# A change to a kernel

A Trainium2 kernel in Tile. Each change is traced through the code before it is run; then its result is given, and at the end why.

## The inputs

From the reference program:

~~~python
kernel_name = 'mk_pixart_resid_d1_seqx_r4_b2ca75'
~~~

The reference program's inputs, by name, type and shape:

~~~text
x: float32 [2, 1024, 256]
cond_1024: float32 [2, 256]
ctx_1024: float32 [2, 77, 256]
L0_xcond_attn1_wq: float32 [256, 1024]
L0_xcond_attn1_wk: float32 [256, 1024]
L0_xcond_attn1_wv: float32 [256, 1024]
L0_xcond_attn1_wo: float32 [1024, 256]
L0_xcond_attn1_bo: float32 [256]
L0_xcond_attn2_wq: float32 [256, 1024]
L0_xcond_attn2_wk: float32 [256, 1024]
L0_xcond_attn2_wv: float32 [256, 1024]
L0_xcond_attn2_wo: float32 [1024, 256]
L0_xcond_attn2_bo: float32 [256]
L0_xcond_ff_w1: float32 [256, 2048]
L0_xcond_ff_b1: float32 [2048]
L0_xcond_ff_w2: float32 [1024, 256]
L0_xcond_ff_b2: float32 [256]
L0_xcond_norm1_w: float32 [256, 512]
L0_xcond_norm1_b: float32 [512]
L0_xcond_norm2_w: float32 [256, 512]
L0_xcond_norm2_b: float32 [512]
L0_xcond_norm3_w: float32 [256, 512]
L0_xcond_norm3_b: float32 [512]
L0_ffn_w1: float32 [1024, 256]
L0_ffn_b1: float32 [1024]
L0_ffn_w2: float32 [256, 1024]
L0_ffn_b2: float32 [256]
~~~

## The kernel

This version passes the check below. Parts that the changes do not touch are left out, as marked.

~~~python
from contextlib import ExitStack
import concourse.bass as bass
import concourse.tile as tile
from concourse import mybir
from concourse.masks import make_identity
from concourse._compat import with_exitstack
FP = mybir.dt.float32
BF = mybir.dt.bfloat16
AF = mybir.ActivationFunctionType
ALU = mybir.AluOpType
AX = mybir.AxisListType
ET = mybir.EngineType
P = 128
B, S, D = 2, 1024, 256
CTX = 77
H, DH = 16, 64
NP = H // 2
INNER = H * DH
DFF = 4 * D
F = 1024
NT = B * S // P
TB = S // P
DC = D // P
EPS = 1e-5
QSCALE = 1.0 / DH ** 0.5
MAGIC = 12582912.0
@with_exitstack
def block_kernel(ctx: ExitStack, tc: tile.TileContext, a: dict, out: bass.AP):
    nc = tc.nc
    PSUM = bass.MemoryType.PSUM
    def g(name):
        return a["L0_" + name]
    ps2 = ctx.enter_context(tc.tile_pool(name="ps2", bufs=2, space=PSUM))
    small_banks = ExitStack()
    def small_pools():
        nonlocal small_banks
        small_banks = ctx.enter_context(ExitStack())
        return [
            small_banks.enter_context(tc.tile_pool(name=n, bufs=2, space=PSUM))
            for n in ("pst", "psa")
        ]
    pst, psa = small_pools()
    def two_banks(name):
        return ps2.tile([P, 1024], FP, tag="s", name=name)
    def bank_t(shape=(P, 512), dt=FP, name="t"):
        return pst.tile(list(shape), dt, tag="t", name=name)
# ... lines 47 to 137 stand in the diff
    def stats(src, blocks):
        n = len(blocks)
        st = small.tile([P, n, 6], FP, tag="st", name="st")
        mv = small.tile([P, n, 2], FP, tag="mv", name="mv")
        rstd = small.tile([P, n], FP, tag="rstd", name="rstd")
        for i, t in enumerate(blocks):
            nc.vector.bn_stats(st[:, i, :], src[:, t, :])
            nc.vector.bn_aggr(mv[:, i, :], st[:, i, :])
        nc.vector.tensor_scalar_add(rstd, mv[:, :, 1], EPS)
        rsqrt(rstd, rstd)
        return mv, rstd
    def normed(dst, src, mv, rstd, i):
        nc.vector.tensor_scalar(
            dst, src, mv[:, i, 0:1], rstd[:, i : i + 1], ALU.subtract, ALU.mult
        )
    def adaln(n, b, xnpool):
        blocks = list(range(b * TB, (b + 1) * TB))
        mv, rstd = stats(r_sb, blocks)
        hT = hpool.tile([P, DC, S], FP, tag="hT", name=f"h{n}T_{b}")
        for half in range(2):
            xn = xnpool.tile([P, 4, D], FP, tag="xn", name=f"xn_{n}_{b}_{half}")
            for i in range(4):
                k = 4 * half + i
                normed(xn[:, i, :], r_sb[:, blocks[k], :], mv, rstd, k)
            for c in range(DC):
                pt = bank_t(name="pt_ln")
                for i in range(4):
                    nc.tensor.transpose(
                        pt[:, i * P : (i + 1) * P], xn[:, i, c * P : (c + 1) * P], ident
                    )
                nc.scalar.activation(
                    hT[:, c, half * 512 : (half + 1) * 512],
                    pt,
                    AF.Identity,
                    bias=scsh[:, n, 1, c, b : b + 1],
                    scale=scsh[:, n, 0, c, b : b + 1],
                )
        return hT
# ... lines 176 to 213 stand in the diff
                )
            o = held[at][:, half * 512 : (half + 1) * 512]
            if which == "q":
                nc.scalar.mul(o, pp, QSCALE)
            else:
                nc.scalar.copy(o, pp)
        def values(b, grp, t):
            if t == 0:
                vs[b, grp] = p2.tile([P, TB, 2 * P], FP, tag="v", name="v")
            pp = piece_bank("pv1")
            for i in range(2):
                for c in range(DC):
# ... lines 226 to 232 stand in the diff
            nc.scalar.copy(
                vs[b, grp][:, t : t + 2, :], pp.rearrange("p (t d) -> p t d", d=256)
            )
        def back_to_tokens(b, grp, t):
            aT = aTs[b, grp]
            po = piece_bank("po")
            for i in range(2):
                for pp in range(2):
# ... lines 241 to 247 stand in the diff
            rv = r_sb[:, b * TB + t : b * TB + t + 2, :]
            nc.vector.tensor_tensor(rv, po.rearrange("p (t d) -> p t d", d=D), rv, ALU.add)
        def place(u):
            return u // (2 * NP), u // 2 % NP, u % 2
        def scores(u, kb):
            b, pair, qh = place(u)
            sc = two_banks("sc")
            for j in range(2):
                rows = slice(j * DH, (j + 1) * DH)
                nc.tensor.matmul(
                    sc[:, j * 512 : (j + 1) * 512],
                    lhsT=kTs[b, pair][rows, kb * P : (kb + 1) * P],
                    rhs=qTs[b, pair][rows, qh * 512 : (qh + 1) * 512],
                    start=True,
                    stop=True,
                )
            sT[u, kb] = p3.tile([P, 1024], FP, tag="sT", name="sT")
            return sc
        def running_max(u, kb, sc):
            if kb == 1:
                maccs[u] = p2.tile([P, 1024], FP, tag="macc", name="macc")
            if kb:
                old = sT[u, 0] if kb == 1 else maccs[u]
                nc.vector.tensor_tensor(maccs[u], old, sc, ALU.max)
        def max_transposed(u):
            mt = two_banks("mt")
            for i in range(8):
                at = slice(i * P, (i + 1) * P)
                nc.tensor.transpose(mt[:, at], maccs[u][:, at], ident)
            mcols[u] = small.tile([P, 8], FP, tag="mcol", name="mcol")
            nc.vector.tensor_reduce(
                mcols[u], mt.rearrange("q (n k) -> q n k", k=P), AX.X, ALU.max
            )
            del maccs[u]
        def max_everywhere(u):
            mbs[u] = psx.tile([P, 1024], FP, tag="mb", name="mb")
            for i in range(8):
                nc.tensor.transpose(
                    mbs[u][:, i * P : (i + 1) * P],
                    mcols[u][:, i : i + 1].to_broadcast([P, P]),
                    ident,
                )
        def shifted(u, kb):
            nc.vector.tensor_tensor(sT[u, kb], sT[u, kb], mbs[u], ALU.subtract)
# ... lines 292 to 297 stand in the diff
                old = sT[u, 0] if kb == 1 else paccs[u]
                nc.gpsimd.tensor_tensor(paccs[u], old, t, ALU.add)
        def times_v(u, kb):
            b, pair, qh = place(u)
            if kb == 0:
                pavs[u] = psx.tile([P, 512], FP, tag="av", name="pav")
            for j in range(2):
                at = pair % 2 * P + j * DH
                nc.tensor.matmul(
                    pavs[u][j * DH : (j + 1) * DH, :],
                    lhsT=vs[b, pair // 2][:, kb, at : at + DH],
                    rhs=sT[u, kb][:, j * 512 : (j + 1) * 512],
                    start=(kb == 0),
                    stop=(kb == TB - 1),
                )
            del sT[u, kb]
        def home(u):
            b, pair, qh = place(u)
            return aTs[b, pair // 2][:, pair % 2, qh * 512 : (qh + 1) * 512]
        def evacuated(u):
            b, pair, qh = place(u)
# ... lines 319 to 355 stand in the diff
                nc.scalar.copy(sT[v, kb], sc)
            v = slot // SLOTS - 1 if q else slot // SLOTS - 2
            old = [(v, 2 * ((q - 1) % SLOTS) + i) for i in range(2)] if 0 <= v < NU else []
            for at in old:
                shifted(*at)
                exponential(*at)
            for v, kb, sc in new:
                running_max(v, kb, sc)
# ... lines 364 to 384 stand in the diff
    wq2 = load_in("xcond_attn2_wq")
    wo2 = load_out("xcond_attn2_wo")
    ffw1 = []
    for c in range(DC):
        t = wring2.tile([P, 2 * DFF], FP, tag="w", name=f"ffw1_{c}")
        nc.sync.dma_start(out=t, in_=g("xcond_ff_w1")[c * P : (c + 1) * P, :])
        ffw1.append(t)
    ffw2 = wring2.tile([P, DFF // P, D], FP, tag="w", name="ffw2")
    nc.sync.dma_start(out=ffw2, in_=g("xcond_ff_w2").rearrange("(c p) n -> p c n", p=P))
    w1raw = wring.tile([P, F // P, D], FP, tag="w", name="w1raw")
    nc.sync.dma_start(out=w1raw, in_=g("ffn_w1").rearrange("(c p) d -> p c d", p=P))
    w2raw = wring.tile([P, DC, F], FP, tag="w", name="w2raw")
    nc.sync.dma_start(out=w2raw, in_=g("ffn_w2").rearrange("(c p) f -> p c f", p=P))
    h2T = []
    with tc.tile_pool(name="cross1", bufs=1) as c1, tc.tile_pool(name="cross2", bufs=2) as c2:
        cT = c1.tile([P, DC, B, CTX], FP, name="cT")
        for b in range(B):
            pt = bank_t(name="pt_c")
            for c in range(DC):
                nc.tensor.transpose(
                    pt[:, c * P : c * P + CTX], ctx_sb[:, b, c * P : (c + 1) * P], ident[:CTX, :CTX]
                )
            nc.vector.tensor_copy(
                cT[:, :, b, :], pt[:, : DC * P].rearrange("p (c k) -> p c k", k=P)[:, :, :CTX]
            )
        k2T = c1.tile([P, NP, B, CTX], FP, name="k2T")
        for pair in range(NP):
            pp = bank_a("pk2")
            for c in range(DC):
                nc.tensor.matmul(
                    pp[:, : B * CTX],
                    lhsT=wk2[:, c, pair * P : (pair + 1) * P],
                    rhs=cT[:, c, :, :].rearrange("p b k -> p (b k)"),
                    start=(c == 0),
                    stop=(c == DC - 1),
                )
            nc.vector.tensor_copy(
                k2T[:, pair, :, :].rearrange("p b k -> p (b k)"), pp[:, : B * CTX]
            )
        v2 = c1.tile([CTX, B, INNER], FP, name="v2")
        for b in range(B):
            for half in range(2):
                pp = bank_a("pv2")
                for c in range(DC):
                    nc.tensor.matmul(
                        pp[:CTX, :],
                        lhsT=cT[:, c, b, :],
                        rhs=wv2[:, c, half * 512 : (half + 1) * 512],
                        start=(c == 0),
                        stop=(c == DC - 1),
                    )
                nc.vector.tensor_copy(v2[:, b, half * 512 : (half + 1) * 512], pp[:CTX, :])
        for b in range(B):
            h2T.append(adaln(1, b, xnpool))
            add_row(r_sb, b, bo2)
        def cross_softmax(q2T, b, j, q0):
            rows = slice(j * DH, (j + 1) * DH)
            sc = two_banks("sc2")
            for pair in range(NP):
                nc.tensor.matmul(
                    sc[:, pair * P : pair * P + CTX],
                    lhsT=q2T[rows, pair, q0 : q0 + P],
                    rhs=k2T[rows, pair, b, :],
                    start=True,
                    stop=True,
                )
            sv = sc.rearrange("p (h k) -> p h k", k=P)[:, :, :CTX]
            m = small.tile([P, NP], FP, tag="m8", name="m8", bufs=3)
            nc.vector.tensor_reduce(m, sv, AX.X, ALU.max)
            pr = c2.tile([P, NP, CTX], FP, tag="pr2", name="pr2", bufs=3)
            nc.vector.tensor_tensor(
                pr, sv, m.unsqueeze(2).to_broadcast([P, NP, CTX]), ALU.subtract
            )
            nc.scalar.activation(pr, pr, AF.Exp)
            tot = small.tile([P, NP], FP, tag="t8", name="t8", bufs=3)
            nc.vector.tensor_reduce(tot, pr, AX.X, ALU.add)
            nc.vector.reciprocal(tot, tot)
            nc.gpsimd.tensor_tensor(
                pr, pr, tot.unsqueeze(2).to_broadcast([P, NP, CTX]), ALU.mult
            )
            return pr
        def cross_transposed(pr, pT, col):
            for half in range(2):
                pt = bank_t(name="pt_p2")
                for i in range(4):
                    nc.tensor.transpose(
                        pt[:CTX, i * P : (i + 1) * P], pr[:, 4 * half + i, :], ident
                    )
                nc.scalar.copy(
                    pT[:, 4 * half : 4 * half + 4, col : col + P],
                    pt[:CTX, :].rearrange("p (k q) -> p k q", q=P),
                )
        def cross_out(b, qh, pTs, aT):
            for pair in range(NP):
                pav = bank_a("pav2")
                for j in range(2):
                    at = pair * P + j * DH
                    nc.tensor.matmul(
                        pav[j * DH : (j + 1) * DH, :],
                        lhsT=v2[:, b, at : at + DH],
                        rhs=pTs[j][:, pair, :],
# ... lines 486 to 488 left out
                nc.vector.tensor_copy(aT[:, pair, :], pav)
            for t in range(0, 4, 2):
                po = bank_a("po2")
                for i in range(2):
                    for pair in range(NP):
                        nc.tensor.matmul(
                            po[:, i * D : (i + 1) * D],
                            lhsT=aT[:, pair, (t + i) * P : (t + i + 1) * P],
                            rhs=wo2[:, pair, :],
                            start=(pair == 0),
                            stop=(pair == NP - 1),
                        )
                at = b * TB + qh * 4 + t
                rv = r_sb[:, at : at + 2, :]
                nc.vector.tensor_tensor(
                    rv, po.rearrange("p (t d) -> p t d", d=D), rv, ALU.add
                )
        late = []
        for b in range(B):
            for qh in range(2):
                q2T = c1.tile([P, NP, 512], FP, tag="q2T", name="q2T")
                for pair in range(NP):
                    pp = bank_a("pq2")
                    for c in range(DC):
                        nc.tensor.matmul(
                            pp,
                            lhsT=wq2[:, c, pair * P : (pair + 1) * P],
                            rhs=h2T[b][:, c, qh * 512 : (qh + 1) * 512],
                            start=(c == 0),
                            stop=(c == DC - 1),
                        )
                    if pair % 2:
                        nc.scalar.mul(q2T[:, pair, :], pp, QSCALE)
                    else:
                        nc.vector.tensor_scalar_mul(q2T[:, pair, :], pp, QSCALE)
                aT = c1.tile([P, NP, 512], FP, tag="aT2", name="aT2")
                pTs = [
                    c2.tile([CTX, NP, 512], FP, tag="pT2", name=f"pT2_{j}") for j in range(2)
                ]
                for qb in range(4):
                    for j in range(2):
# ... lines 530 to 534 left out
                        late.append(step)
                        if len(late) > 2:
                            late.pop(0)()
# ... lines 538 to 540 left out
    for b in range(B):
        h3T.append(adaln(2, b, xnpool))
        add_row(r_sb, b, ffb2)
    w1T = fpool.tile([P, DC, F], BF, name="w1T")
    w2T = fpool.tile([P, F // P, D], BF, name="w2T")
    with tc.tile_pool(name="glu", bufs=2) as gp:
        def ternary(raw, name):
            flat = raw.rearrange("p c n -> p (c n)")
            part = small.tile([P, 1], FP, tag="wpart", name="wpart")
            nc.vector.tensor_reduce(part, flat, AX.X, ALU.add, apply_absolute_value=True)
            pm = bank_a("pm")
            nc.tensor.matmul(pm[:, 0:1], lhsT=ones, rhs=part, start=True, stop=True)
            sw = fpool.tile([P, 1], FP, name="sw_" + name)
            nc.vector.tensor_scalar(sw, pm[:, 0:1], 1.0 / (F * D), 1e-5, ALU.mult, ALU.max)
            inv = small.tile([P, 1], FP, tag="winv", name="winv")
            nc.vector.reciprocal(inv, sw)
            nc.vector.tensor_scalar(flat, flat, inv, 1.0, ALU.mult, ALU.min)
            nc.vector.tensor_scalar(flat, flat, -1.0, MAGIC, ALU.max, ALU.add)
            wq = gp.tile([P, F * D // P], BF, tag="wq", name="wq_" + name)
            nc.vector.tensor_scalar(wq, flat, MAGIC, None, ALU.subtract)
            return wq, sw
        wq, sw1 = ternary(w1raw, "w1")
        for c in range(DC):
            pt = bank_t((P, F // P, P), BF, "pt_w1")
            for f in range(F // P):
                at = f * D + c * P
                nc.tensor.transpose(pt[:, f, :], wq[:, at : at + P], ident_bf)
            nc.vector.tensor_copy(w1T[:, c, :], pt.rearrange("p f q -> p (f q)"))
        wq, sw2 = ternary(w2raw, "w2")
        for half in range(2):
            pt = bank_t((P, 4, D), BF, "pt_w2")
            for i in range(4):
                for c in range(DC):
                    at = c * F + (4 * half + i) * P
                    nc.tensor.transpose(pt[:, i, c * P : (c + 1) * P], wq[:, at : at + P], ident_bf)
            nc.vector.tensor_copy(w2T[:, 4 * half : 4 * half + 4, :], pt)
        def glu_out(t0, gT):
            for t in range(0, 4, 2):
                po = bank_a("po3")
                for i in range(2):
                    for f in range(DFF // P):
                        nc.tensor.matmul(
                            po[:, i * D : (i + 1) * D],
# ... lines 584 to 588 left out
                rv = r_sb[:, t0 + t : t0 + t + 2, :]
                xw = gp.tile([P, 2, D], FP, tag="xw", name="xw")
                nc.sync.dma_start(out=xw, in_=xv[:, t0 + t : t0 + t + 2, :])
                nc.vector.tensor_tensor(
                    rv, po.rearrange("p (t d) -> p t d", d=D), rv, ALU.add
                )
                nc.gpsimd.tensor_tensor(rv, xw, rv, ALU.add)
        last = None
        for b in range(B):
            for half in range(2):
                gT = gp.tile([P, DFF // P, 512], FP, tag="gT", name="gT")
                for f in range(DFF // P):
                    pu = two_banks("pu")
                    for k in range(2):
                        for c in range(DC):
                            at = k * DFF + f * P
                            nc.tensor.matmul(
                                pu[:, k * 512 : (k + 1) * 512],
                                lhsT=ffw1[c][:, at : at + P],
                                rhs=h3T[b][:, c, half * 512 : (half + 1) * 512],
                                start=(c == 0),
                                stop=(c == DC - 1),
                            )
                    ge = gp.tile([P, 512], FP, tag="ge", name="ge", bufs=3)
                    nc.scalar.activation(
                        ge, pu[:, 512:], AF.Gelu, bias=vecT[:, 20 + f : 21 + f]
                    )
                    nc.vector.scalar_tensor_tensor(
                        gT[:, f, :], pu[:, :512], vecT[:, 12 + f : 13 + f], ge, ALU.add, ALU.mult
# ... lines 618 to 620 left out
                last = (b * TB + half * 4, gT)
        glu_out(*last)
    mid_stack.close()
    x_sb = r_sb
    with tc.tile_pool(name="q1", bufs=1) as q1, tc.tile_pool(name="q2", bufs=2) as q2:
        def scales(ssq, am, width, sw, name):
            rms = q1.tile([P, NT], FP, name="rms_" + name)
            qs = q1.tile([P, NT], FP, name="qs_" + name)
            inv = q1.tile([P, NT], FP, name="inv_" + name)
            nc.vector.tensor_scalar(rms, ssq, 1.0 / width, EPS, ALU.mult, ALU.add)
            rsqrt(rms, rms)
            nc.vector.tensor_tensor(am, am, rms, ALU.mult)
            nc.vector.tensor_scalar_max(am, am, 1e-5)
            nc.vector.reciprocal(qs, am)
            nc.vector.tensor_scalar_mul(qs, qs, 127.0)
            nc.vector.tensor_scalar(inv, am, 1.0 / 127.0, sw, ALU.mult, ALU.mult)
            return rms, qs, inv
        def quantised_T(src, n, t, rms, qs):
            tmp = q2.tile([P, n * P], FP, tag=f"tmp{n}", name="tmp")
            nc.vector.tensor_scalar(
                tmp, src, rms[:, t : t + 1], qs[:, t : t + 1], ALU.mult, ALU.mult
# ... lines 642 to 644 left out
            nc.vector.tensor_scalar(
                qi.rearrange("p n q -> p (n q)"), tmp, MAGIC, MAGIC, ALU.add, ALU.subtract
            )
            pt = bank_t((P, n, P), BF, "pt_q")
            for i in range(n):
                nc.tensor.transpose(pt[:, i, :], qi[:, i, :], ident_bf)
            qT = q2.tile([P, n, P], BF, tag=f"qT{n}", name="qT")
            nc.scalar.copy(qT, pt)
            return qT
        ssq1 = q1.tile([P, NT], FP, name="ssq1")
        am1 = q1.tile([P, NT], FP, name="am1")
        ssq2 = q1.tile([P, NT], FP, name="ssq2")
        am2 = q1.tile([P, NT], FP, name="am2")
        hg = q1.tile([P, NT, F], FP, name="hg")
        def measure(src, width, ssq, am, t):
            sq = q1.tile([P, F], BF, tag="sq", name="sq")
            nc.scalar.activation(sq[:, :width], src, AF.Square, accum_out=ssq[:, t : t + 1])
            nc.vector.tensor_reduce(
                am[:, t : t + 1], src, AX.X, ALU.max, apply_absolute_value=True
            )
        z = q1.tile([P, NT, D], FP, name="z")
        mv, rstd = stats(x_sb, list(range(NT)))
        for t in range(NT):
            normed(z[:, t, :], x_sb[:, t, :], mv, rstd, t)
            measure(z[:, t, :], D, ssq1, am1, t)
        for b in range(B):
            add_row(x_sb, b, qb2)
        rms, qs, inv = scales(ssq1, am1, D, sw1, "1")
        nextT = quantised_T(z[:, 0, :], DC, 0, rms, qs)
        for t in range(NT):
            zT = nextT
            if t + 1 < NT:
                nextT = quantised_T(z[:, t + 1, :], DC, t + 1, rms, qs)
            pu = two_banks("pu1")
            for half in range(2):
                for c in range(DC):
                    nc.tensor.matmul(
                        pu[:, half * 512 : (half + 1) * 512],
                        lhsT=zT[:, c, :],
                        rhs=w1T[:, c, half * 512 : (half + 1) * 512],
                        start=(c == 0),
                        stop=(c == DC - 1),
                    )
            hv = hg[:, t, :]
            nc.vector.scalar_tensor_tensor(
                hv, pu, inv[:, t : t + 1], qb1, ALU.mult, ALU.add
            )
            nc.scalar.activation(hv, hv, AF.Gelu)
            measure(hv, F, ssq2, am2, t)
        rms, qs, inv = scales(ssq2, am2, F, sw2, "2")
        ov = out.rearrange("b (t p) d -> p (b t) d", p=P)
        nextT = quantised_T(hg[:, 0, :], F // P, 0, rms, qs)
        for t in range(NT):
            hqT = nextT
            if t + 1 < NT:
                nextT = quantised_T(hg[:, t + 1, :], F // P, t + 1, rms, qs)
            po = bank_a("po4")
            for f in range(F // P):
                nc.tensor.matmul(
                    po[:, :D],
# ... lines 705 to 707 left out
                    stop=(f == F // P - 1),
                )
            nc.vector.scalar_tensor_tensor(
                x_sb[:, t, :], po[:, :D], inv[:, t : t + 1], x_sb[:, t, :], ALU.mult, ALU.add
# ... lines 712 to 718 left out
_INS = (["x", "cond_1024", "ctx_1024"] + ["L0_xcond_" + n for n in _X]
        + ["L0_ffn_w1", "L0_ffn_b1", "L0_ffn_w2", "L0_ffn_b2"])
def kernel(**inputs):
# ... lines 722 to 734 left out
    o = nc.dram_tensor("out_0_dram", (B, S, D), FP, kind="ExternalOutput").ap()
# ... lines 736 to 739 left out
~~~

## The check

Each version is built for the chip and then run in the instruction-level simulator with its race detector on. The run must end, and the outputs must be finite and agree with the reference within bounds. A version can fail by a data race, a semaphore race, a deadlock, NaN or inf, wrong values, a read of memory that it has not written, or a refusal by the build. The simulator fills memory that was never written with NaN and refuses most reads of bytes that still belong to an earlier tile. Tile gives a tile its slot at its first write; tiles of one tag take their slots in the order in which the code first writes them, while other ready work may be reordered; a deadlock over slots is found when the kernel is built.

## Change 1, to the kernel above

~~~diff
--- before.py
+++ after.py
@@ -47,91 +47,22 @@
     def bank_a(name="acc"):
         return psa.tile([P, 512], FP, tag="a", name=name)
     const = ctx.enter_context(tc.tile_pool(name="const", bufs=1))
-    wring = ctx.enter_context(tc.tile_pool(name="wring", bufs=4))
     small = ctx.enter_context(tc.tile_pool(name="small", bufs=2))
     hpool = ctx.enter_context(tc.tile_pool(name="hT", bufs=2))
     r_sb = const.tile([P, NT, D], FP, name="r_sb")
     xv = a["x"].rearrange("b (t p) d -> p (b t) d", p=P)
-    x_stack = ExitStack()
-    xpool = x_stack.enter_context(tc.tile_pool(name="x0", bufs=1))
-    xnpool = x_stack.enter_context(tc.tile_pool(name="xn0", bufs=2))
-    x_in = xpool.tile([P, NT, D], FP, name="x_in")
-    for i in range(0, NT, 4):
-        nc.sync.dma_start(out=x_in[:, i : i + 4, :], in_=xv[:, i : i + 4, :])
-    NV = 32
-    start_stack = ExitStack()
     ident = const.tile([P, P], FP, name="ident")
     make_identity(nc, ident)
     ident_bf = const.tile([P, P], BF, name="ident_bf")
-    nc.vector.tensor_copy(ident_bf, ident)
     ones = const.tile([P, P], FP, name="ones")
     nc.gpsimd.memset(ones, 1.0)
+    NV = 32
     vecT = const.tile([P, NV], FP, name="vecT")
     scsh = const.tile([P, 3, 2, DC, B], FP, name="scsh")
-    start = start_stack.enter_context(tc.tile_pool(name="start", bufs=1))
-    vec = start.tile([NV, P], FP, name="vec")
-    for n in range(3):
-        nc.sync.dma_start(
-            out=vec[4 * n : 4 * n + 4, :],
-            in_=g(f"xcond_norm{n + 1}_b").rearrange("(o p) -> o p", p=P),
-        )
-    nc.sync.dma_start(out=vec[12:28, :], in_=g("xcond_ff_b1").rearrange("(o p) -> o p", p=P))
-    for c in range(DC):
-        nc.sync.dma_start(
-            out=vec[28 + B * c : 28 + B * (c + 1), :], in_=a["cond_1024"][:, c * P : (c + 1) * P]
-        )
-    nw = start.tile([P, 3, DC, 2 * D], FP, name="nw")
-    for n in range(3):
-        nc.sync.dma_start(
-            out=nw[:, n, :, :], in_=g(f"xcond_norm{n + 1}_w").rearrange("(c p) f -> p c f", p=P)
-        )
-    def load_in(name):
-        t = wring.tile([P, DC, INNER], FP, tag="w", name="w_" + name)
-        nc.sync.dma_start(out=t, in_=g(name).rearrange("(c p) n -> p c n", p=P))
-        return t
-    def load_out(name):
-        t = wring.tile([P, NP, D], FP, tag="w", name="w_" + name)
-        nc.sync.dma_start(out=t, in_=g(name).rearrange("(c p) n -> p c n", p=P))
-        return t
-    wv1 = load_in("xcond_attn1_wv")
-    wq1 = load_in("xcond_attn1_wq")
-    wk1 = load_in("xcond_attn1_wk")
-    wo1 = load_out("xcond_attn1_wo")
     def load_row(name, n):
         t = const.tile([P, n], FP, name="row_" + name)
         nc.sync.dma_start(out=t, in_=g(name).partition_broadcast(P))
         return t
-    bo1 = load_row("xcond_attn1_bo", D)
-    bo2 = load_row("xcond_attn2_bo", D)
-    ffb2 = load_row("xcond_ff_b2", D)
-    qb1 = load_row("ffn_b1", F)
-    qb2 = load_row("ffn_b2", D)
-    ctx_sb = const.tile([CTX, B, D], FP, name="ctx_sb")
-    nc.sync.dma_start(out=ctx_sb, in_=a["ctx_1024"].rearrange("b k d -> k b d"))
-    pv = bank_t(name="pv")
-    nc.tensor.transpose(pv[:, :NV], vec, ident[:NV, :NV])
-    nc.vector.tensor_copy(vecT, pv[:, :NV])
-    pe = bank_a("pe")
-    for n in range(3):
-        for oc in range(4):
-            at = (n * 4 + oc) * B
-            for c in range(DC):
-                nc.tensor.matmul(
-                    pe[:, at : at + B],
-                    lhsT=nw[:, n, c, oc * P : (oc + 1) * P],
-                    rhs=vecT[:, 28 + B * c : 28 + B * (c + 1)],
-                    start=(c == 0),
-                    stop=(c == DC - 1),
-                )
-    nc.vector.tensor_tensor(
-        scsh.rearrange("p n s c b -> p (n s c) b"),
-        pe[:, : 12 * B].rearrange("p (o b) -> p o b", b=B),
-        vecT[:, 0:12].unsqueeze(2).to_broadcast([P, 12, B]),
-        ALU.add,
-    )
-    for n in range(3):
-        nc.vector.tensor_scalar_add(scsh[:, n, 0, :, :], scsh[:, n, 0, :, :], 1.0)
-    start_stack.close()
     def rsqrt(dst, src):
         nc.scalar.sqrt(dst, src)
         nc.vector.reciprocal(dst, dst)
@@ -176,38 +107,99 @@
     def add_row(dst, b, row):
         v = dst[:, b * TB : (b + 1) * TB, :]
         nc.gpsimd.tensor_tensor(v, v, row.unsqueeze(1).to_broadcast([P, TB, D]), ALU.add)
-    h1T = []
-    for b in range(B):
-        blocks = list(range(b * TB, (b + 1) * TB))
-        mv, rstd = stats(x_in, blocks)
-        for i, t in enumerate(blocks):
-            normed(r_sb[:, t, :], x_in[:, t, :], mv, rstd, i)
-        h1T.append(adaln(0, b, xnpool))
-        add_row(r_sb, b, bo1)
-    x_stack.close()
     NU = B * NP * 2
     SLOTS = TB // 2
     LAG = 6
     small_banks.close()
-    with tc.tile_pool(name="self1", bufs=1) as p1, tc.tile_pool(
-        name="self2", bufs=2
-    ) as p2, tc.tile_pool(name="self3", bufs=14) as p3, tc.tile_pool(
-        name="psx", bufs=1, space=PSUM
-    ) as psx, tc.manual_schedule(engines={ET.PE, ET.DVE, ET.Activation, ET.Pool}):
+    with ExitStack() as sa:
+        p1 = sa.enter_context(tc.tile_pool(name="self1", bufs=1))
+        p2 = sa.enter_context(tc.tile_pool(name="self2", bufs=2))
+        p3 = sa.enter_context(tc.tile_pool(name="self3", bufs=14))
+        xnp = sa.enter_context(tc.tile_pool(name="xn1", bufs=2))
+        psx = sa.enter_context(tc.tile_pool(name="psx", bufs=1, space=PSUM))
+        sa.enter_context(
+            tc.manual_schedule(engines={ET.PE, ET.DVE, ET.Activation, ET.Pool})
+        )
         qTs, kTs, vs, aTs, pavs, mcols, mbs = {}, {}, {}, {}, {}, {}, {}
-        sT, maccs, paccs = {}, {}, {}
+        sT, maccs, paccs, rinvs, tots = {}, {}, {}, {}, {}
+        wqs, wks, wvs, wos = {}, {}, {}, {}
+        def load_pair(n):
+            at = n % NP * P
+            for held, w in ((wks, "wk"), (wqs, "wq")):
+                held[n] = p2.tile([P, DC, P], FP, tag=w, name=w)
+                nc.sync.dma_start(
+                    out=held[n],
+                    in_=g("xcond_attn1_" + w).rearrange("(c p) n -> p c n", p=P)[
+                        :, :, at : at + P
+                    ],
+                )
+        def load_wv(n):
+            at = n % (NP // 2) * 256
+            wvs[n] = p2.tile([P, DC, 256], FP, tag="wv", name="wv")
+            nc.sync.dma_start(
+                out=wvs[n],
+                in_=g("xcond_attn1_wv").rearrange("(c p) n -> p c n", p=P)[:, :, at : at + 256],
+            )
+        def load_wo(n):
+            at = n % (NP // 2) * 2
+            wos[n] = p2.tile([P, 2, D], FP, tag="wo", name="wo")
+            nc.sync.dma_start(
+                out=wos[n],
+                in_=g("xcond_attn1_wo").rearrange("(c p) n -> p c n", p=P)[:, at : at + 2, :],
+            )
+        vec = p1.tile([NV, P], FP, name="vec")
+        nw = p1.tile([P, 3, DC, 2 * D], FP, name="nw")
+        for n in range(3):
+            nc.scalar.dma_start(
+                out=vec[4 * n : 4 * n + 4, :],
+                in_=g(f"xcond_norm{n + 1}_b").rearrange("(o p) -> o p", p=P),
+            )
+        for c in range(DC):
+            nc.scalar.dma_start(
+                out=vec[28 + B * c : 28 + B * (c + 1), :],
+                in_=a["cond_1024"][:, c * P : (c + 1) * P],
+            )
+        nc.scalar.dma_start(
+            out=vec[12:28, :], in_=g("xcond_ff_b1").rearrange("(o p) -> o p", p=P)
+        )
+        def load_x(t, n):
+            nc.sync.dma_start(out=r_sb[:, t : t + n, :], in_=xv[:, t : t + n, :])
+        def load_nw(n):
+            nc.sync.dma_start(
+                out=nw[:, n, :, :], in_=g(f"xcond_norm{n + 1}_w").rearrange("(c p) f -> p c f", p=P)
+            )
+        load_x(0, 2)
+        load_x(2, 2)
+        load_nw(0)
+        load_x(4, 4)
+        load_pair(0)
+        load_wv(0)
+        load_x(8, 4)
+        load_x(12, 4)
+        load_pair(1)
+        bo1 = load_row("xcond_attn1_bo", D)
+        load_nw(1)
+        load_nw(2)
+        load_wo(0)
+        bo2 = load_row("xcond_attn2_bo", D)
+        ffb2 = load_row("xcond_ff_b2", D)
+        qb1 = load_row("ffn_b1", F)
+        qb2 = load_row("ffn_b2", D)
+        ctx_sb = const.tile([CTX, B, D], FP, name="ctx_sb")
+        nc.sync.dma_start(out=ctx_sb, in_=a["ctx_1024"].rearrange("b k d -> k b d"))
         def piece_bank(name):
             return psx.tile([P, 512], FP, tag="f", name=name)
         def project(b, pair, which, half):
-            held, w = (qTs, wq1) if which == "q" else (kTs, wk1)
+            held, w = (qTs, wqs) if which == "q" else (kTs, wks)
             at = (b, pair)
+            w = w[b * NP + pair]
             if half == 0:
                 held[at] = p2.tile([P, S], FP, tag=which + "T", name=which + "T")
             pp = piece_bank("pp")
             for c in range(DC):
                 nc.tensor.matmul(
                     pp,
-                    lhsT=w[:, c, pair * P : (pair + 1) * P],
+                    lhsT=w[:, c, :],
                     rhs=h1T[b][:, c, half * 512 : (half + 1) * 512],
                     start=(c == 0),
                     stop=(c == DC - 1),
@@ -226,7 +218,7 @@
                     nc.tensor.matmul(
                         pp[:, i * 256 : (i + 1) * 256],
                         lhsT=h1T[b][:, c, (t + i) * P : (t + i + 1) * P],
-                        rhs=wv1[:, c, grp * 256 : (grp + 1) * 256],
+                        rhs=wvs[b * NP // 2 + grp][:, c, :],
                         start=(c == 0),
                         stop=(c == DC - 1),
                     )
@@ -241,7 +233,7 @@
                     nc.tensor.matmul(
                         po[:, i * D : (i + 1) * D],
                         lhsT=aT[:, pp, (t + i) * P : (t + i + 1) * P],
-                        rhs=wo1[:, 2 * grp + pp, :],
+                        rhs=wos[b * NP // 2 + grp][:, pp, :],
                         start=(pp == 0),
                         stop=(pp == 1),
                     )
@@ -292,6 +284,8 @@
         def exponential(u, kb):
             t = sT[u, kb]
             nc.scalar.activation(t, t, AF.Exp)
+            if u == NU - 1:
+                return
             if kb == 1:
                 paccs[u] = p2.tile([P, 1024], FP, tag="pacc", name="pacc")
             if kb:
@@ -319,37 +313,139 @@
             if pair % 2 == 0 and qh == 0:
                 aTs[b, pair // 2] = p2.tile([P, 2, S], FP, tag="aT", name="aT")
             nc.scalar.copy(home(u), pavs.pop(u))
-        def normalised(u):
-            tot = two_banks("tot")
+        def sums_by_ones(tot, src, start, stop):
             for j in range(2):
                 nc.tensor.matmul(
                     tot[j * DH : (j + 1) * DH, :512],
                     lhsT=ones[:, :DH],
-                    rhs=paccs[u][:, j * 512 : (j + 1) * 512],
-                    start=True,
-                    stop=True,
-                )
-            rinv = p1.tile([P, 512], FP, tag="rinv", name="rinv")
-            nc.vector.reciprocal(rinv, tot[:, :512])
-            nc.gpsimd.tensor_tensor(home(u), home(u), rinv, ALU.mult)
-            del paccs[u]
-        pieces = {}
-        for n in range(B * NP // 2):
+                    rhs=src[:, j * 512 : (j + 1) * 512],
+                    start=start,
+                    stop=stop,
+                )
+        def summed(u):
+            if u in paccs:
+                tots[u] = two_banks("tot")
+                sums_by_ones(tots[u], paccs.pop(u), True, True)
+            rinvs[u] = p1.tile([P, 512], FP, tag="rinv", name="rinv")
+            nc.scalar.copy(rinvs[u], tots.pop(u)[:, :512])
+        def inverted(u, part):
+            at = slice(part * P, (part + 1) * P)
+            nc.vector.reciprocal(rinvs[u][:, at], rinvs[u][:, at])
+        def normalised(u):
+            nc.gpsimd.tensor_tensor(home(u), home(u), rinvs.pop(u), ALU.mult)
+        h1T, mvs, rws, xns = {}, {}, {}, {}
+        def first_stats(b, half):
+            st = small.tile([P, 4, 6], FP, tag="st4", name="st")
+            mv = mvs[b, half] = small.tile([P, 4, 2], FP, tag="mv4", name="mv", bufs=4)
+            rw = rws[b, half] = small.tile([P, 3, 4], FP, tag="rw4", name="rw", bufs=4)
+            for i in range(4):
+                nc.vector.bn_stats(st[:, i, :], r_sb[:, b * TB + 4 * half + i, :])
+                nc.vector.bn_aggr(mv[:, i, :], st[:, i, :])
+            nc.vector.tensor_scalar(rw[:, 0, :], mv[:, :, 1], 1.0 + EPS, EPS * EPS, ALU.mult, ALU.add)
+            nc.vector.tensor_scalar_add(rw[:, 1, :], mv[:, :, 1], EPS)
+            rsqrt(rw[:, :2, :], rw[:, :2, :])
+        def first_xn(b, half, on_act):
+            xn = xns[b, half] = xnp.tile([P, 4, D], FP, tag="xn", name="xn")
+            mv, rw = mvs[b, half], rws[b, half]
+            if on_act:
+                nc.vector.scalar_tensor_tensor(
+                    rw[:, 2, :], mv[:, :, 0], -1.0, rw[:, 0, :], ALU.mult, ALU.mult
+                )
+            for i in range(4):
+                src = r_sb[:, b * TB + 4 * half + i, :]
+                if on_act:
+                    nc.scalar.activation(
+                        xn[:, i, :], src, AF.Identity,
+                        bias=rw[:, 2, i : i + 1], scale=rw[:, 0, i : i + 1],
+                    )
+                else:
+                    normed(xn[:, i, :], src, mv, rw[:, 0, :], i)
+        def first_T(b, half, c):
+            if b not in h1T:
+                h1T[b] = hpool.tile([P, DC, S], FP, tag="hT", name=f"h1T_{b}")
+            pt = psx.tile([P, 512], FP, tag="av", name="pt_ln")
+            for i in range(4):
+                nc.tensor.transpose(
+                    pt[:, i * P : (i + 1) * P], xns[b, half][:, i, c * P : (c + 1) * P], ident
+                )
+            nc.scalar.activation(
+                h1T[b][:, c, half * 512 : (half + 1) * 512],
+                pt,
+                AF.Identity,
+                bias=scsh[:, 0, 1, c, b : b + 1],
+                scale=scsh[:, 0, 0, c, b : b + 1],
+            )
+        def first_y(b, half):
+            for i in range(4):
+                v = r_sb[:, b * TB + 4 * half + i, :]
+                nc.gpsimd.tensor_scalar(
+                    v, v, mvs[b, half][:, i, 0:1], rws[b, half][:, 1, i : i + 1],
+                    ALU.subtract, ALU.mult,
+                )
+        def shift_scale(n):
+            pe = psx.tile([P, 512], FP, tag="av", name="pe")
+            for oc in range(4):
+                for c in range(DC):
+                    nc.tensor.matmul(
+                        pe[:, oc * B : (oc + 1) * B],
+                        lhsT=nw[:, n, c, oc * P : (oc + 1) * P],
+                        rhs=vecT[:, 28 + B * c : 28 + B * (c + 1)],
+                        start=(c == 0),
+                        stop=(c == DC - 1),
+                    )
+            nc.vector.tensor_tensor(
+                scsh[:, n, :, :, :].rearrange("p s c b -> p (s c) b"),
+                pe[:, : 4 * B].rearrange("p (o b) -> p o b", b=B),
+                vecT[:, 4 * n : 4 * n + 4].unsqueeze(2).to_broadcast([P, 4, B]),
+                ALU.add,
+            )
+            nc.vector.tensor_scalar_add(scsh[:, n, 0, :, :], scsh[:, n, 0, :, :], 1.0)
+        pieces, extras = {}, {}
+        NG = B * NP // 2
+        for n in range(NG):
             b, grp = n // (NP // 2), n % (NP // 2)
             at = 4 * SLOTS * n
             for k in range(4):
                 which, half = "kq"[k // 2], k % 2
                 pieces[at + k if n else at + 4 + k] = (project, b, 2 * grp + 1, which, half)
-                pieces[at + 4 * SLOTS + 7 + k] = (back_to_tokens, b, grp, 2 * k)
+                pieces[at + 25 + k if n < NG - 1 else at + (20, 21, 23, 24)[k]] = (
+                    back_to_tokens, b, grp, 2 * k
+                )
                 if n:
-                    pieces[at - 5 + k] = (project, b, 2 * grp, which, half)
-                pieces[at + (0, 4, 5, 6)[k] - 1 + (k > 0) if n else at + k] = (
-                    values, b, grp, 2 * k
-                )
-        for k in range(4):
-            project(0, 0, "kq"[k // 2], k % 2)
+                    pieces[at + (-9, -8, -3, -2)[k]] = (project, b, 2 * grp, which, half)
+                pieces[at + (-1, 4, 5, 6)[k] if n else at + k] = (values, b, grp, 2 * k)
+            if n + 1 < NG:
+                extras.setdefault(at + 1, []).append((load_pair, 2 * n + 2))
+                extras.setdefault(at + 2, []).append((load_wv, n + 1))
+                extras.setdefault(at + 5, []).append((load_pair, 2 * n + 3))
+                extras.setdefault(at + 12, []).append((load_wo, n + 1))
+        extras[0] = [(first_stats, 1, 0), (project, 0, 0, "k", 1)]
+        extras[1].insert(0, (project, 0, 0, "q", 1))
+        extras[1] += [(first_stats, 1, 1), (first_xn, 1, 0, False)]
+        extras[2] += [(first_y, 1, 0), (first_T, 1, 0, 0), (first_T, 1, 0, 1)]
+        extras[3] = [(first_xn, 1, 1, False), (first_y, 1, 1), (first_T, 1, 1, 0),
+                     (first_T, 1, 1, 1), (add_row, r_sb, 1, bo1)]
+        extras[4] = [(shift_scale, 1)]
+        extras[5] += [(shift_scale, 2)]
+        pv = psx.tile([P, 512], FP, tag="f", name="pv")
+        nc.tensor.transpose(pv[:, :NV], vec, ident[:NV, :NV])
+        nc.vector.tensor_copy(vecT, pv[:, :NV])
+        first_stats(0, 0)
+        first_xn(0, 0, True)
+        first_y(0, 0)
+        first_stats(0, 1)
+        shift_scale(0)
+        first_T(0, 0, 0)
+        first_T(0, 0, 1)
+        first_xn(0, 1, False)
+        first_y(0, 1)
+        project(0, 0, "k", 0)
+        first_T(0, 1, 0)
+        project(0, 0, "q", 0)
+        first_T(0, 1, 1)
+        add_row(r_sb, 0, bo1)
         NS = NU * SLOTS
-        for slot in range(NS + 4 * SLOTS):
+        for slot in range(NS + 12):
             u, q = slot // SLOTS, slot % SLOTS
             new = [(u, 2 * q + i, scores(u, 2 * q + i)) for i in range(2)] if slot < NS else []
             for v, kb, sc in new:
@@ -364,21 +460,54 @@
             w, k = (slot - LAG) // SLOTS, (slot - LAG) % SLOTS
             if 0 <= w < NU:
                 for i in range(2):
+                    if w == NU - 1:
+                        if not k and not i:
+                            tots[w] = two_banks("tot")
+                        sums_by_ones(tots[w], sT[w, 2 * k + i], k + i == 0, k == SLOTS - 1 and i == 1)
                     times_v(w, 2 * k + i)
                 if k == SLOTS - 1:
                     evacuated(w)
             if q == 0 and 0 <= u - 1 < NU:
                 max_transposed(u - 1)
-            if q == 2 and 0 <= u - 2 < NU:
-                normalised(u - 2)
+            if slot == NS + 5:
+                summed(NU - 1)
+                for part in range(4):
+                    inverted(NU - 1, part)
+                normalised(NU - 1)
+            elif q == 2 and 0 <= u - 2 < NU - 1:
+                summed(u - 2)
+                inverted(u - 2, 0)
+            elif q == 3 and 0 <= u - 2 < NU - 1:
+                inverted(u - 2, 1)
+                if u - 2 == NU - 2:
+                    for part in range(2, 4):
+                        inverted(u - 2, part)
+                    normalised(u - 2)
+            elif q == 0 and 0 <= u - 3 < NU - 2:
+                inverted(u - 3, 2)
+                inverted(u - 3, 3)
+                normalised(u - 3)
+            for job in extras.pop(slot, []):
+                job[0](*job[1:])
             if slot in pieces:
                 pieces[slot][0](*pieces[slot][1:])
             if q == 0 and 0 <= u - 1 < NU:
                 max_everywhere(u - 1)
+        assert not extras and max(pieces) < NS + 12
     pst, psa = small_pools()
     fpool = ctx.enter_context(tc.tile_pool(name="ffn", bufs=1))
     mid_stack = ExitStack()
     xnpool = mid_stack.enter_context(tc.tile_pool(name="xn", bufs=2))
+    wring = mid_stack.enter_context(tc.tile_pool(name="wring", bufs=4))
+    nc.vector.tensor_copy(ident_bf, ident)
+    def load_in(name):
+        t = wring.tile([P, DC, INNER], FP, tag="w", name="w_" + name)
+        nc.sync.dma_start(out=t, in_=g(name).rearrange("(c p) n -> p c n", p=P))
+        return t
+    def load_out(name):
+        t = wring.tile([P, NP, D], FP, tag="w", name="w_" + name)
+        nc.sync.dma_start(out=t, in_=g(name).rearrange("(c p) n -> p c n", p=P))
+        return t
     wring2 = mid_stack.enter_context(tc.tile_pool(name="wring2", bufs=3))
     wk2 = load_in("xcond_attn2_wk")
     wv2 = load_in("xcond_attn2_wv")
~~~

### Trace

1. Hunks in order.
 a. Head: `wring`, `x0`, `xn0` and `start` pools leave; `x_in`, the up-front weight loads and the `pv`/`pe` setup go; `ident_bf`'s copy moves down.
 b. The `h1T` loop goes. The self-attention pools become an ExitStack with a new `xn1` pool; `wk`, `wq`, `wv`, `wo` become two-buffer rings in `p2`; `vec` and `nw` move to `p1`; x is loaded straight into `r_sb`.
 c. `project`, `values` and `back_to_tokens` index the new weight dicts.
 d. `exponential` returns early for `u == NU - 1`.
 e. `normalised` splits into `summed`, `inverted`, `normalised`; `first_stats`, `first_xn`, `first_T`, `first_y`, `shift_scale` are new.
 f. The `pieces` offsets change; `extras` is new; the loop runs `NS + 12` slots.
 g. The slot body: ones-matmuls into `tots` for the last unit, a new order for the sums.
 h. After the loop: `wring`, the `ident_bf` copy and the loaders return, under `mid_stack`.

2. SBUF space. const 28128 + hT 16384 + small about 2048 = 46560 bytes. p1: 512 + 12288 + 2048 = 14848. p2: 38912 × 2 = 77824. p3: 14 × 4096 = 57344. xn1: 8192. Total 204768 of 212992 (224 KiB less the 16 KiB scratch, as the Trainium skill's SBUF page counts it). The cross stage: 46560 + ffn 8256 + xn 8192 + wring 32768 + wring2 24576 + c1 about 47120 + c2 40160 = about 207,700, leaving about 5,100 bytes. Both fit.

3. PSUM: `ps2` holds 2 × 2 banks; `psx` holds `f` 1, `mb` 2, `av` 1. That is 8, and `small_banks.close()` has closed `pst` and `psa`.

4. Does `av` with one buffer block? `first_T` uses it before the loop and in slots 2 and 3, `shift_scale` before the loop and in slots 4 and 5. `pavs[0]` is first written when `slot - LAG` is 0, slot 6. Each earlier user is drained by an ACT or DVE instruction written right after it. No overlap.

5. Weight rings. `load_pair(2)` sits in `extras[1]` behind the inserted `(project, 0, 0, "q", 1)`, the last reader of `wqs[0]`. `load_pair(3)` at slot 5 waits for readers of pair 1 in slots 5 and 6; those are written later but need nothing from that DMA. `load_wo(n+1)` at `at + 12` waits for `back_to_tokens` of n-1, at slots `at + 9` to `at + 12`. All these waits end.

6. First LayerNorm. `rw[:, 0, :]` is 1/sqrt(v(1+EPS)+EPS²), the product of the two successive normalisations, and `first_y` stores the single one with `rw[:, 1, :]`. Each `first_y` follows its `first_xn`, so x is read before it is overwritten. `shift_scale(0)` comes before `first_T(0, 0, 0)`. The algebra holds.

7. Last unit, NU = 32, NS = 128. `tots[31]` is taken at slot 130 (w = 31, k = 0), and `summed(30)` takes the other `s` buffer in that slot; scores ended at slot 127. The ones-matmuls start at `k + i == 0`, in separate quadrant pairs for j = 0 and 1, so neither `start` clears the other's bits (the PSUM page gives the zero region as bank × written quadrants). `sT` is read before `times_v` deletes it. `normalised(31)` at slot 133 comes before its readers at 135 and 136; `normalised(30)` at 131 comes before 132. This order holds.

8. The `pieces` dict, by hand. SLOTS = TB // 2 = 4, so `at = 16 n`.
 n = 0: `pieces[at + k if n else at + 4 + k]` fills 4, 5, 6, 7 with `project(0, 1, …)` for ("k",0), ("k",1), ("q",0), ("q",1). `values` fills 0 to 3; `back_to_tokens` fills 25 to 28.
 n = 1, at = 16: projections of pair 3 go to 16 to 19; `pieces[at + (-9, -8, -3, -2)[k]]` fills 7, 8, 13, 14 with `project(0, 2, …)`; `values` fills 15, 20, 21, 22; `back_to_tokens` fills 41 to 44.
 Key 7 is assigned twice. A dict keeps the later value, so `pieces[7]` ends as `(project, 0, 2, "k", 0)` and `(project, 0, 1, "q", 1)` is lost. The removed offsets, `at - 5 + k`, gave 11 to 14 for n = 1 and did not meet 7.

9. Are other keys doubled? Modulo 16, for n ≥ 1: {0–3}, {7, 8, 13, 14}, {15, 4, 5, 6}, {9–12}, all distinct. For n = 2: 23 and 24 lie before 25; 29 and 30 after 28. For n = 7: 132, 133, 135, 136 are free. Only key 7 collides.

10. Is the lost call made elsewhere? `extras` holds `(project, 0, 0, "k", 1)` and `(project, 0, 0, "q", 1)`, both pair 0. The lines before the loop project only pair 0, half 0. `assert not extras and max(pieces) < NS + 12` does not count the pieces. Nothing writes `qTs[0, 1][:, 512:1024]`; slot 6 allocates that tile and writes columns 0 to 511 only.

11. Who reads it? `place(3)` gives b = 0, pair = 1, qh = 1. `scores(3, kb)` in slots 12 to 15 takes `rhs=qTs[b, pair][rows, qh * 512 : (qh + 1) * 512]`, columns 512 to 1023. Could an earlier tile have left finite data there? `qTs[0, 0]` is the first tile of tag `qT` and `qTs[0, 1]` the second, so with `bufs=2` it takes the unused buffer. No SBUF pool was closed before `self2` opened. These bytes were never written, and the simulator holds NaN in them.

12. Does the build stop earlier over slots? The lost projection wrote into a tile already allocated in slot 6, so its absence leaves no tile waiting. `kTs[0, 2]` at slot 7 needs the buffer of `kTs[0, 0]`, whose last read is `scores` of u = 1 in slot 7, written before the piece. No cycle is found. After the loop, `ident_bf` is copied before its first use in the transposes of `wq` for `w1T`, and `wring` stays open through `w1raw` and `w2raw`.

13. Weighing. The one fault found is certain on any schedule: the overwritten key 7 removes the only writer of half of `qTs[0, 1]`, and the PE reads that half from slot 12. The read of unwritten bytes comes first. The forecast is a failure by a read of never-written memory, with a NaN report as the nearest alternative label.

Verdict before the run: it reads memory that it has not written, or goes out of bounds (chance of passing: 2 in 100).

### Result

The version read memory that it had not written, or went out of bounds.

~~~text
RuntimeError: Attempt to read data for sbuf tensor qT_511 (id: 71) accessed memory that's uninitialized
~~~

## Trying a fix

Step 8 found this fault: key 7 is assigned twice, so `(project, 0, 1, "q", 1)` is lost. The message's uninitialized `qT_511` is the `qT` tile whose columns 512 to 1023 `scores(3, kb)` reads. Pair 2's two "k" pieces must move to 8 and 9.

~~~diff
--- before.py
+++ after.py
@@ -413,5 +413,6 @@
                 )
                 if n:
-                    pieces[at + (-9, -8, -3, -2)[k]] = (project, b, 2 * grp, which, half)
+                    shift = 1 if n == 1 and k < 2 else 0
+                    pieces[at + (-9, -8, -3, -2)[k] + shift] = (project, b, 2 * grp, which, half)
                 pieces[at + (-1, 4, 5, 6)[k] if n else at + k] = (values, b, grp, 2 * k)
             if n + 1 < NG:
~~~

Slot 7 keeps pair 1's last projection before `scores(3, kb)` starts at slot 12. Slots 8 and 9 are otherwise unused, keep half 0 before half 1, and precede pair 2's scores at slot 16. No byte is added. `load_pair(3)` now waits for its slot 7 reader, which needs nothing from that DMA. The remaining risk is a fault in the later, so far unreached stages. Chance of passing: 88 in 100.

The patched version passed the check.

The run confirms that the doubled key was the fault and that no later stage fails; it does not test other placements, and the patched version was not run on a chip. The patch cures the fault and gives up no part of the change: pair 2's two "k" projections come one slot later. "must move to 8 and 9" is too strong: slots 9 and 10 are free as well, and `at - 5 + k` gave 11 to 14.

## Why change 1 failed

The deciding rule comes from the code: a dict key holds one value, so two jobs on one slot leave only the later assignment, and nothing reports the loss. Before the change the offsets `at - 5 + k` kept the two groups of projections apart. A chip would be harmed too (not run): unit 3 would score against whatever bytes lie in the half that nothing wrote.

The trace in hindsight. Step 8 decided it by listing the keys, and steps 9 to 11 carried the lost job to its reader; these steps hold.

Step 12 predicted no slot cycle; both versions were built and run, which settles that. Step 5's early loads and step 7's tail stand unchanged in the patched version, which passed. There `load_pair(3)`, still at slot 5, has one reader of pair 1 more to wait for than step 5 counted, the restored projection in slot 7. No second fault showed.

To carry over. When a change moves jobs in a schedule kept as a dict with one job per slot, list every key and check that none is assigned twice, above all where the special offsets of the first and the last group (here n = 0 and n = NG - 1) meet the general ones. An assertion on the largest key does not count lost jobs.
